# A change to a kernel

A Trainium2 kernel in raw Bass. Each change is traced through the code before it is run; then its result is given, and at the end why.

## The inputs

The reference program's inputs, by name, type and shape:

~~~text
x: float32 [2, 512, 1024]
pos_BxS: int32 [2, 512]
ctx_1024: float32 [2, 1024, 256]
L0_attn_scales_q: float32 [8, 4096]
L0_attn_scales_k: float32 [8, 1024]
L0_attn_scales_v: float32 [8, 1024]
L0_attn_scales_o: float32 [32, 1024]
L0_attn_qw_q: int32 [1024, 4096]
L0_attn_qw_k: int32 [1024, 1024]
L0_attn_qw_v: int32 [1024, 1024]
L0_attn_qw_o: int32 [4096, 1024]
L0_xattn_attn_read_w: float32 [256, 3, 4]
L0_xattn_attn_read_g: float32 [768]
L0_xattn_attn_read_b: float32 [768]
L0_xattn_qkv_w: float32 [3, 256, 256]
L0_xattn_attn_wod_w: float32 [264, 256]
L0_xattn_attn_wab_w: float32 [112, 256]
L0_xattn_attn_wab_b: float32 [112]
L0_xattn_attn_du_w: float32 [256, 8]
L0_xattn_attn_du_b: float32 [256]
L0_xattn_mlp_read_w: float32 [256, 2, 4]
L0_xattn_mlp_read_g: float32 [512]
L0_xattn_mlp_read_b: float32 [512]
L0_xattn_mlp_wod_w: float32 [264, 1024]
L0_xattn_mlp_wab_w: float32 [112, 1024]
L0_xattn_mlp_wab_b: float32 [112]
L0_xattn_mlp_du_w: float32 [256, 8]
L0_xattn_mlp_du_b: float32 [256]
L0_ffn_qweight: int32 [8, 1024, 32]
L0_ffn_lut4: float32 [1024, 16]
L0_ffn_lut8: float32 [1024, 256]
L0_ffn_bias: float32 [1024]
~~~

## The kernel

This version passes the check below. Parts that the changes do not touch are left out, as marked.

~~~python
from contextlib import ExitStack
import numpy as np
import concourse.bass as bass
from concourse import mybir
F32 = mybir.dt.float32
F32R = mybir.dt.float32r
BF16 = mybir.dt.bfloat16
I32 = mybir.dt.int32
ALU = mybir.AluOpType
ACT = mybir.ActivationFunctionType
AX = mybir.AxisListType
P = 128
B, S, D = 2, 512, 1024
TOK = B * S
NT = TOK // P
KT = D // P
# ... lines 17 to 45 left out
        self.before, self.each = before, each
# ... lines 47 to 51 left out
        def _(pool):
            for s in sems:
                pool.sem_clear(s)
# ... lines 55 to 58 left out
    def sb(name, shape, dt=F32, c=ctx):
        return c.enter_context(nc.sbuf_tensor(name, shape, dt))
    def sem(name):
        return ctx.enter_context(nc.semaphore(name))
    acc = sb("acc", [P, KT, TOK])
    ident = sb("ident", [P, P])
# ... lines 65 to 68 left out
        mask = sb("mask", [P, P], BF16, att)
        eps = sb("eps", [P, 1], F32, att)
# ... lines 71 to 73 left out
def layernorm_in(nc, a, acc, zT_hi, zT_lo, ident, ident_bf, mask, eps):
    x_t = a["x"].rearrange("b (t p) d -> (b t) p d", p=P)
    with ExitStack() as ctx:
        def sb(name, shape, dt=F32):
            return ctx.enter_context(nc.sbuf_tensor(name, shape, dt))
        used = []
        def sem(name):
            used.append(ctx.enter_context(nc.semaphore(name)))
            return used[-1]
# ... lines 83 to 89 left out
        pt = ctx.enter_context(nc.psum_tensor("ln_pt", [P, 4, 512], F32))
        loaded = [sem(f"ln_loaded{i}") for i in range(NT)]
        made, var_ready, sd_ready = sem("ln_made"), sem("ln_var"), sem("ln_sd_ready")
        chain, z_ready, turned, hi_done, lo_done = (sem(f"ln_{n}") for n in
                                                    ("chain", "z_ready", "turned", "hi", "lo"))
        ctx.callback(lambda: retire(nc, used))
        block = ctx.enter_context(nc.Block())
        @block.sync
        def _(sp):
            for i in range(NT):
                sp.dma_start(x[:, i, :], x_t[i]).then_inc(loaded[i], 16)
        @block.gpsimd
        def _(pool):
            pool.memset(ident[:], 1.0).then_inc(made, 1)
            pool.memset(mask[:], 0.0).then_inc(made, 1)
            pool.memset(eps[:], LN_EPS).then_inc(made, 1)
            pool.wait_ge(made, 3)
            pool.affine_select(out=ident[:], in_=ident[:], compare_op=ALU.is_equal, fill=0.0, base=0,
                               pattern=[[-1, P]], channel_multiplier=1).then_inc(made, 1)
            pool.affine_select(out=mask[:], in_=mask[:], compare_op=ALU.is_ge, fill=MASKED, base=0,
                               pattern=[[1, P]], channel_multiplier=-1).then_inc(made, 1)
            pool.wait_ge(made, 5)
            pool.tensor_copy(ident_bf[:], ident[:]).then_inc(made, 1)
            pool.memset(acc[:], 0.0).then_inc(made, 1)
# ... lines 114 to 116 left out
            def link(ins):
                n[0] += 1
                ins.then_inc(chain, 1)
                dve.wait_ge(chain, n[0])
# ... lines 121 to 168 left out
        def _(pe):
            pe.wait_ge(made, 4)
            for i in range(NT):
                pe.wait_ge(z_ready, i + 1)
                for h in range(2):
                    u = 2 * i + h
                    if u >= 4:
                        pe.wait_ge(lo_done, u - 3)
                    for k in range(4):
                        c = (4 * h + k) * P
                        ins = pe.transpose(pt[:, u % 4, k * P:(k + 1) * P], z[:, i % 2, c:c + P], ident[:])
                    ins.then_inc(turned, 1)
def attention_loop(nc, a, acc, zT_hi, zT_lo, ident, ident_bf, mask):
    with ExitStack() as ctx:
        def sb(name, shape, dt=F32):
            return ctx.enter_context(nc.sbuf_tensor(name, shape, dt))
        def psum(name, shape):
            return ctx.enter_context(nc.psum_tensor(name, shape, F32))
        used = []
        def sem(name):
            used.append(ctx.enter_context(nc.semaphore(name)))
            return used[-1]
# ... lines 191 to 202 left out
        total, inv_total = sb("total", [P, len(TILES)]), sb("inv_total", [P, len(TILES)])
        pj = [psum(f"pj{i}", [P, TOK]) for i in range(2)]
        ps = [psum(f"ps{i}", [P, S]) for i in range(2)]
        pt = psum("pt", [P, S])
# ... lines 207 to 252 left out
        block = ctx.enter_context(nc.Block())
# ... lines 254 to 625 left out
XH, XC = 256, 4
IC = XH // P
XNH, XHD = 16, 16
RH, HS = 16, 16
DR = 8
M = 1024
MT = M // P
N_B, N_SKIP, N_A = RH * (XC - 1), RH, RH * (XC - 1)
C_DL, C_B, C_SKIP, C_A = XH, XH + DR, XH + DR + N_B, XH + DR + N_B + N_SKIP
OD = C_A + N_A
SP = N_A + XH
# ... lines 637 to 642 left out
class Chain:
    def __init__(self, eng, sem):
        self.eng, self.sem, self.n = eng, sem, 0
    def __call__(self, ins):
        self.n += 1
        ins.then_inc(self.sem, 1)
        self.eng.wait_ge(self.sem, self.n)
def scope(nc, ctx):
    def sb(name, shape, dt=F32):
        return ctx.enter_context(nc.sbuf_tensor(name, shape, dt))
    def psum(name, shape, dt=F32):
        return ctx.enter_context(nc.psum_tensor(name, shape, dt))
    def sem(name):
        return ctx.enter_context(nc.semaphore(name))
# ... lines 657 to 664 left out
def residual_norm(nc, a, acc, ident, eps, x1, h):
    x_t = a["x"].rearrange("b (t p) d -> (b t) p d", p=P)
    with ExitStack() as ctx:
        sb, psum, sem = scope(nc, ctx)
        st, mv = sb("r_st", [P, NT, 2, 6]), sb("r_mv", [P, NT, 2])
        sd, r, t = sb("r_sd", [P, NT]), sb("r_r", [P, NT]), sb("r_t", [P, NT])
        pt = [psum(f"r_pt{i}", [P, D]) for i in range(2)]
        loaded = [sem(f"r_loaded{i}") for i in range(NT)]
        chain, turned, added, var_ready, sd_ready, done = (sem(f"r_{n}") for n in (
            "chain", "turned", "added", "var", "sd", "done"))
        block = ctx.enter_context(nc.Block())
        @block.sync
        def _(sp):
            for i in range(NT):
                sp.dma_start(x1[:, i, :], x_t[i]).then_inc(loaded[i], 16)
        @block.tensor
        def _(pe):
            for i in range(NT):
                if i >= 2:
                    pe.wait_ge(added, i - 1)
                for k in range(KT):
                    ins = pe.transpose(pt[i % 2][:, k * P:(k + 1) * P], acc[:, k, i * P:(i + 1) * P], ident[:])
                ins.then_inc(turned, 1)
        @block.scalar
        def _(act):
            for i in range(NT):
                act.wait_ge(var_ready, i + 1)
                act.activation(sd[:, i:i + 1], mv[:, i, 1:2], ACT.Sqrt, bias=eps[:]).then_inc(sd_ready, 1)
        @block.vector
        def _(dve):
            link = Chain(dve, chain)
            def finish(i):
# ... lines 697 to 699 left out
                dve.tensor_scalar(h[:, i, :], x1[:, i, :], mv[:, i, 0:1], t[:, c],
                                  ALU.subtract, ALU.mult).then_inc(done, 1)
            for i in range(NT):
                dve.wait_ge(loaded[i], 16)
                dve.wait_ge(turned, i + 1)
                dve.tensor_tensor(x1[:, i, :], pt[i % 2][:], x1[:, i, :], ALU.add).then_inc(added, 1)
                dve.wait_ge(added, i + 1)
                dve.bn_stats(st[:, i, 0, :], x1[:, i, 0:512])
                link(dve.bn_stats(st[:, i, 1, :], x1[:, i, 512:1024]))
                dve.bn_aggr(mv[:, i, :], st[:, i].rearrange("p h s -> p (h s)")).then_inc(var_ready, 1)
# ... lines 710 to 716 stand in the diff
        wbd = sb(name + "wbd", [P, KT, n_out, 32])
        hT = [sb(f"{name}hT{i}", [P, D]) for i in range(2)]
        yn = [sb(f"{name}yn{i}", [P, n_out * XH]) for i in range(2)]
        st, mv = sb(name + "st", [P, NT, n_out, 6]), sb(name + "mv", [P, NT, n_out, 2])
        sd, r, t = (sb(name + n, [P, NT, n_out]) for n in ("sd", "r", "t"))
        p_h = [psum(f"{name}ph{i}", [P, 512]) for i in range(2)]
        p_y = [psum(f"{name}py{i}", [P, 2, 512]) for i in range(2)]
        p_t = [psum(f"{name}pt{i}", [P, 512]) for i in range(2)]
        made, moved, chain, ht, hc, ydone, var_ready, sd_ready, yn_done, yt, yc = (sem(name + n) for n in (
            "made", "moved", "chain", "ht", "hc", "ydone", "var", "sdr", "yn_done", "yt", "yc"))
        block = ctx.enter_context(nc.Block())
        nb = n_out * IC
        def y_view(i, o):
            return p_y[i % 2][:, :, 0:4 * W].rearrange(
                "p b (k o j) -> p b k o j", o=n_out, j=32)[:, :, :, o, :]
        @block.gpsimd
        def _(pool):
            for k in range(KT):
                ins = pool.tensor_tensor(
# ... lines 736 to 749 stand in the diff
        def _(pe):
# ... lines 751 to 759 left out
            def products(i):
                pe.wait_ge(hc, 2 * i + 2)
                if i >= 2:
                    pe.wait_ge(yn_done, n_out * (i - 1))
# ... lines 764 to 766 left out
                                    start=True, stop=True)
# ... lines 768 to 775 stand in the diff
                        continue
                    if i:
                        pe.wait_ge(yc, nb * (i - 1) + n1)
                    for n in range(n0, n1):
# ... lines 780 to 787 stand in the diff
                products(i)
# ... lines 789 to 794 left out
        def _(dve):
            link = Chain(dve, chain)
            def finish(i):
# ... lines 798 to 801 left out
                for o in range(n_out):
                    dve.tensor_scalar(yn[i % 2][:, o * XH:(o + 1) * XH].rearrange("p (b k j) -> p b k j", b=2, j=32),
                                      y_view(i, o), mv[:, i, o, 0:1], t[:, i, o:o + 1],
                                      ALU.subtract, ALU.mult).then_inc(yn_done, 1)
            for i in range(NT):
                dve.wait_ge(ydone, i + 1)
                for o in range(n_out):
                    ins = dve.bn_stats(st[:, i, o, :], y_view(i, o))
                link(ins)
                for o in range(n_out):
                    ins = dve.bn_aggr(mv[:, i, o, :], st[:, i, o, :])
# ... lines 813 to 820 stand in the diff
            def copy_h(i):
# ... lines 822 to 826 left out
            def root(i):
                act.wait_ge(var_ready, i + 1)
                act.activation(sd[:, i], mv[:, i, :, 1], ACT.Sqrt, bias=eps[:]).then_inc(sd_ready, 1)
            def copy_y(i):
                for n in range(nb):
# ... lines 832 to 839 stand in the diff
                    copy_h(i + 1)
# ... lines 841 to 844 left out
def rope_angles(nc, pos, inv, qkvT, swapT, cos_r, sin_r):
    with ExitStack() as ctx:
        sb, psum, sem = scope(nc, ctx)
# ... lines 848 to 851 left out
        chain, ready, trig = sem("a_chain"), sem("a_ready"), sem("a_trig")
        block = ctx.enter_context(nc.Block())
        @block.gpsimd
        def _(pool):
            for ic in range(IC):
                w = qkvT[:, ic, 0:2 * XH].rearrange("p (n a e) -> p n a e", a=2, e=8)
                ws = swapT[:, ic].rearrange("p (n a e) -> p n a e", a=2, e=8)
                for h in range(2):
                    pool.tensor_copy(ws[:, :, h, :], w[:, :, 1 - h, :])
# ... lines 861 to 890 left out
        def _(act):
            act.wait_ge(ready, 1)
            act.activation(ang_sin[:], red[:, 0], ACT.Sin).then_inc(trig, 1)
            act.activation(ang_cos[:], red[:, 1], ACT.Sin).then_inc(trig, 1)
GH = 4
NG = B * XNH // GH
# ... lines 897 to 908 left out
ROUNDS = [(0, c, w) for c in range(2) for w in range(2)] + [(1, c, w) for c in range(2) for w in range(2)]
LATER = {STEP + 1: 4, STEP + 3: 5, 2 * STEP + 1: 6, 2 * STEP + 3: 7}
END = STEP * NG + OUT_TURN
def cross_attention(nc, inT, qkvT, swapT, cos_r, sin_r, mask, ident, ident_r, ident_bf, ring, o_all, kept):
    scale = XHD ** -0.5
    with ExitStack() as ctx:
        sb, psum, sem = scope(nc, ctx)
# ... lines 916 to 931 left out
        p_w, p_t = psum("x_pw", [P, S]), psum("x_pt", [P, S])
# ... lines 933 to 937 left out
        stored = [sem(f"x_stored{r}") for r in range(len(ROUNDS))]
        loaded = [sem(f"x_loaded{g}") for g in range(NG)]
        block = ctx.enter_context(nc.Block())
# ... lines 941 to 957 left out
            def load(g):
                b, hg = group(g)
                c = hg // 2
                for w, t in enumerate((hq, hk)):
                    sp.wait_ge(stored[ROUNDS.index((b, c, w))], 32)
                    for n in range(4):
                        part = n // 2 if w == 0 else n % 2
                        f = hg * GH * XHD
                        src = kept[w, part, f:f + GH * XHD, b * S:(b + 1) * S].rearrange("(j r) t -> r j t", r=XHD)
                        sp.dma_start(t[g % RING][n * XHD:(n + 1) * XHD].bitcast(F32), src).then_inc(loaded[g], 16)
# ... lines 968 to 981 left out
            def add(r):
                pool.wait_ge(prod1, r + 1)
                pool.wait_ge(prod2, r + 1)
                if r:
                    pool.wait_ge(lo_done, r)
                pool.tensor_tensor(y[:], t1[:], t2[:], ALU.add).then_inc(y_done, 1)
# ... lines 988 to 1184 left out
        def _(act):
# ... lines 1186 to 1229 left out
            for t in range(END):
                for g in range(NG):
# ... lines 1232 to 1235 left out
                        exponential(g, at - 1 - S_FROM)
                    if at - 1 in PV_FROM and PV_FROM[at - 1] == 2:
# ... lines 1238 to 1244 stand in the diff
        e = sb(name + "e", [P, NT, SP])
        sp_ = sb(name + "sp", [P, NT, SP])
        dlT = sb(name + "dlT", [DR, 2, P])
        if src is not None:
# ... lines 1249 to 1276 stand in the diff
                sp.dma_start(dst, from_dram).then_inc(fetched, 16)
            if fetch or prefetch:
                sp.wait_ge(fetched, 16 * (len(fetch) + len(prefetch)))
        @block.tensor
        def _(pe):
            def turn(i):
                if i >= 2:
                    pe.wait_ge(sc_, i - 1)
                for c in range(IC):
                    ins = pe.transpose(p_t[i % 2][:, c * P:(c + 1) * P], src[:, i, c * P:(c + 1) * P], ident[:])
                ins.then_inc(st_, 1)
# ... lines 1288 to 1301 left out
            def delta(i):
# ... lines 1303 to 1306 left out
                pe.matmul(p_d[i % 2][:, 0:XH], ones[:], du_b[:], start=False, stop=True).then_inc(dd, 1)
            if src is not None:
                turn(0)
            for i in range(NT + 2):
                if src is not None and i + 1 < NT:
# ... lines 1312 to 1319 stand in the diff
                    delta(i - 2)
        @block.scalar
        def _(act):
            for i in range(NT + 3):
# ... lines 1324 to 1335 left out
                        act.wait_ge(dd, i - 3)
                    act.activation(dlT[:, (i - 2) % 2, :], p_l[0:DR, 0:P], ACT.Copy).then_inc(dl_c, 1)
# ... lines 1338 to 1343 stand in the diff
            act.wait_ge(abs_done, 1)
            act.activation(e[:], e[:], ACT.Exp, scale=-1.0).then_inc(e1, 1)
            act.wait_ge(e1, 1)
            act.activation(e[:], e[:], ACT.Ln, bias=1.0).then_inc(l1, 1)
            for i in range(NT):
                act.wait_ge(da, i + 1)
                act.activation(ab[i % 2][:], ab[i % 2][:], ACT.Exp, scale=-1.0).then_inc(ex, 1)
# ... lines 1351 to 1361 stand in the diff
            dve.wait_ge(sp_done, 1)
            link(dve.tensor_scalar(nb_[:], sp_[:, :, 0:N_A], SSM_EPS, -1.0, ALU.add, ALU.mult))
            link(dve.reciprocal(rb[:], nb_[:]))
            link(dve.tensor_tensor(nb_[:], rb[:], od[:, :, C_B:C_B + N_B], ALU.mult))
            def rate(i):
# ... lines 1367 to 1369 left out
                dve.tensor_tensor(ab[i % 2][:].rearrange("p (s r) c -> p s r c", r=RH),
                                  sp_[:, i, N_A:SP].rearrange("p (s r) -> p s r", r=RH).unsqueeze(3).to_broadcast([P, HS, RH, 3]),
                                  sp_[:, i, 0:N_A].rearrange("p (r c) -> p r c", c=3).unsqueeze(1).to_broadcast([P, HS, RH, 3]),
                                  ALU.mult).then_inc(da, 1)
            def update(i):
                j = i % 2
# ... lines 1376 to 1389 stand in the diff
                    rate(i + 1)
# ... lines 1391 to 1398 stand in the diff
                hv = h[:, i].rearrange("p (n c) -> p n c", c=XC)
                if i >= 2:
                    pool.wait_ge(poolc, 2 * (i - 1))
                pool.tensor_tensor(sk[j][:].rearrange("p (s r) -> p s r", r=RH),
                                   sp_[:, i, N_A:SP].rearrange("p (s r) -> p s r", r=RH),
                                   od[:, i, C_SKIP:C_SKIP + N_SKIP].unsqueeze(1).to_broadcast([P, HS, RH]),
                                   ALU.mult).then_inc(sk1, 1)
# ... lines 1406 to 1412 left out
                pool.tensor_tensor(ha[j], hv[:, :, 0:3], ab[j][:], ALU.mult).then_inc(ha_done, 1)
def mlp(nc, inT, wT, yT, deq, fT):
    with ExitStack() as ctx:
        sb, psum, sem = scope(nc, ctx)
        sg = [sb(f"m_sg{i}", [P, S]) for i in range(2)]
        p_g = [psum(f"m_g{i}", [P, S]) for i in range(3)]
        p_u = [psum(f"m_u{i}", [P, S]) for i in range(3)]
        done, silu, mul = sem("m_done"), sem("m_silu"), sem("m_mul")
# ... lines 1421 to 1441 stand in the diff
                    for ic in range(IC):
# ... lines 1443 to 1468 stand in the diff
        z = [sb(f"f_z{i}", [P, D]) for i in range(2)]
        st, mv = sb("f_st", [P, NT, 2, 6]), sb("f_mv", [P, NT, 2])
        sd, r, t = sb("f_sd", [P, NT]), sb("f_r", [P, NT]), sb("f_t", [P, NT])
        pt = [psum(f"f_pt{i}", [P, 512]) for i in range(4)]
        chain, added, var_ready, sd_ready, z_ready, turned, copied = (sem(f"f_{n}") for n in (
            "chain", "added", "var", "sdr", "z_ready", "turned", "copied"))
        block = ctx.enter_context(nc.Block())
        @block.gpsimd
        def _(pool):
            for i in range(NT):
                pool.tensor_tensor(x1[:, i, :], x1[:, i, :], h[:, i, :], ALU.add).then_inc(added, 1)
# ... lines 1480 to 1499 left out
        def _(act):
            for i in range(NT + 1):
                if i < NT:
                    act.wait_ge(var_ready, i + 1)
                    act.activation(sd[:, i:i + 1], mv[:, i, 1:2], ACT.Sqrt, bias=eps[:]).then_inc(sd_ready, 1)
                if i:
                    for g in range(2):
                        u = 2 * (i - 1) + g
                        act.wait_ge(turned, u + 1)
                        act.activation(zT[:, 4 * g:4 * g + 4, (i - 1) * P:i * P],
                                       pt[u % 4][:].rearrange("p (k c) -> p k c", c=P), ACT.Copy).then_inc(copied, 1)
        @block.tensor
        def _(pe):
            for i in range(NT):
                pe.wait_ge(z_ready, i + 1)
                for g in range(2):
                    u = 2 * i + g
                    if u >= 4:
                        pe.wait_ge(copied, u - 3)
                    for k in range(4):
# ... lines 1520 to 1597 stand in the diff
                pe.wait_ge(self.copied, u)
            for k in range(4):
# ... lines 1600 to 1657 stand in the diff
        made, done, loaded = sem("c_made"), sem("c_done"), sem("c_loaded")
        block = ctx.enter_context(nc.Block())
        @block.sync
        def _(sp):
            for dst, src in loads:
                sp.dma_start(dst, src).then_inc(loaded, 16)
            sp.wait_ge(loaded, 16 * len(loads))
        @block.gpsimd
        def _(pool):
# ... lines 1667 to 1669 left out
            pool.wait_ge(made, 4)
            pool.affine_select(out=mask[:], in_=mask[:], compare_op=ALU.is_ge, fill=-MASKED, base=0,
                               pattern=[[1, P]], channel_multiplier=-1)
            pool.affine_select(out=half_mask[:], in_=half_mask[:], compare_op=ALU.is_ge, fill=0.0, base=0,
                               pattern=[[-XC, 32]], channel_multiplier=1).then_inc(made, 1)
            pool.wait_ge(made, 5)
            pool.affine_select(out=half_mask[:], in_=half_mask[:], compare_op=ALU.is_ge, fill=0.0, base=XC - 1,
                               pattern=[[XC, 32]], channel_multiplier=-1).then_inc(done, 1)
# ... lines 1678 to 1683 stand in the diff
        block = ctx.enter_context(nc.Block())
        @block.sync
        def _(sp):
            for dst, src in pairs:
                sp.dma_start(dst, src).then_inc(s, 16)
            sp.wait_ge(s, 16 * len(pairs))
def program(nc, a, out):
    with ExitStack() as keep:
        sb, psum, sem = scope(nc, keep)
        acc, ident, ident_bf = attention_program(nc, keep, a)
        h = sb("h", [P, NT, D])
        deq = Dequantiser(nc, keep, a, ident)
        ident_r, eps, mask = sb("ident_r", [P, P], F32R), sb("eps2", [P, 1]), sb("mask2", [P, P], BF16)
        half_mask, ones = sb("half_mask", [P, 32]), sb("ones", [1, P])
        rw1, g1, b1 = sb("rw1", [P, KT * 3]), sb("g1", [P, 3 * IC]), sb("b1", [P, 3 * IC])
        rw2, g2, b2 = sb("rw2", [P, KT * 2]), sb("g2", [P, 2 * IC]), sb("b2", [P, 2 * IC])
        o_all = acc[:, 3 * IC:, :].rearrange("p a (b s) -> p (a b) s", s=XH)
        with ExitStack() as xat:
            sbx, _, _ = scope(nc, xat)
            qkvT, swapT = sbx("qkvT", [P, IC, 3 * XH]), sbx("swapT", [P, IC, 2 * XH])
            pos, inv = sbx("pos", [P, NT], I32), sbx("inv", [P, 8])
# ... lines 1705 to 1711 stand in the diff
            x1_kept = nc.dram_tensor("x1_kept", [P, NT, D], F32, kind="Internal").ap()
            qk_kept = nc.dram_tensor("qk_kept", [2, 2, XH, TOK], F32, kind="Internal").ap()
            with ExitStack() as rd:
# ... lines 1715 to 1722 stand in the diff
        fT = sb("fT", [P, KT, D])
        odT1, bias1, duT1, dub1 = (sb("odT1", [P, IC, OD]), sb("bias1", [1, OD]), sb("duT1", [DR, XH]),
                                   sb("dub1", [1, XH]))
        bias2, duT2, dub2 = sb("bias2", [1, OD]), sb("duT2", [DR, XH]), sb("dub2", [1, XH])
        load(nc, "l4", [(odT1[:], a["odT1"]), (bias1[:], a["bias1"]),
                            (duT1[:], a["duT1"]), (dub1[:], a["dub1"]), (bias2[:], a["bias2"]),
                            (duT2[:], a["duT2"]), (dub2[:], a["dub2"])])
        odT2 = sb("odT2", [P, MT, OD])
# ... lines 1731 to 1752 stand in the diff
    r = {"x": c(inputs["x"])}
# ... lines 1754 to 1780 left out
    inv = (1.0 / 10000.0 ** (np.arange(0, HD, 2, dtype=np.float32) / np.float32(HD))).astype(np.float32)
# ... lines 1782 to 1788 left out
            "inv": np.tile(freq, (P, 1))}
# ... lines 1790 to 1801 left out
~~~

## The check

Each version is built for the chip and then run in the instruction-level simulator with its race detector on. The run must end, and the outputs must be finite and agree with the reference within bounds. A version can fail by a data race, a semaphore race, a deadlock, NaN or inf, wrong values, a read of memory that it has not written, or a refusal by the build. The simulator fills memory that was never written with NaN and refuses most reads of bytes that still belong to an earlier tile. The race detector takes semaphore waits and drains, with what follows from them, as order. Queue order serves between TensorE's matmuls and transposes, except in the row-tile case below; on another engine it does not order a compute instruction's write after an earlier compute instruction's read, whatever the distance. It also counts as data races, when nothing orders them, two engines on one PSUM bank and 32-partition quadrant, reads included; two matmuls from different row tiles of one tiling mode into one bank and quadrant; and two Pool instructions in which different Q7 cores both read or both write the same 16 partitions, the cores being counted from each operand's start partition. A wait on an engine's compute instruction covers its earlier compute instructions. Most reads of SBUF or PSUM bytes last written under another tensor's name are refused, padding included.

## Change 1, to the kernel above

~~~diff
--- before.py
+++ after.py
@@ -710,7 +710,7 @@
                 if i:
                     finish(i - 1)
             finish(NT - 1)
-def rat_read(nc, name, h, rw, gam, bet, n_out, ident, eps, half_mask, inT, deq, turn_o, make_o, fT=None, spill=()):
+def rat_read(nc, name, h, rw, gam, bet, n_out, ident, eps, half_mask, inT, spill=()):
     W = n_out * 32
     with ExitStack() as ctx:
         sb, psum, sem = scope(nc, ctx)
@@ -736,14 +736,10 @@
                     wbd[:, k], rw[:, k * n_out:(k + 1) * n_out].unsqueeze(2).to_broadcast([P, n_out, 32]),
                     half_mask[:].unsqueeze(1).to_broadcast([P, n_out, 32]), ALU.mult)
             ins.then_inc(made, 1)
-            for o in make_o:
-                deq.add(pool, o)
         @block.sync
         def _(sp):
-            deq.load(sp, make_o[0])
             for dst, src in spill:
                 sp.dma_start(dst, src).then_inc(moved, 16)
-            deq.load(sp, make_o[1])
             if spill:
                 sp.wait_ge(moved, 16 * len(spill))
         @block.tensor
@@ -768,8 +764,6 @@
                 ins.then_inc(ydone, 1)
             def turn_y(i):
                 pe.wait_ge(yn_done, n_out * (i + 1))
-                if i == 0 and turn_o:
-                    pe.wait_ge(deq.copied, 2 * (turn_o[-1] + 1))
                 for b in range(2):
                     n0, n1 = (0, min(4, nb)) if b == 0 else (4, nb)
                     if n1 <= n0:
@@ -780,8 +774,6 @@
                         ins = pe.transpose(p_t[b][:, (n - n0) * P:(n - n0 + 1) * P],
                                            yn[i % 2][:, n * P:(n + 1) * P], ident[:])
                         ins.then_inc(yt, 1)
-            for o in turn_o:
-                deq.turn(pe, o, p_t[0])
             pe.wait_ge(made, 1)
             turn_h(0)
             for i in range(NT):
@@ -813,8 +805,6 @@
                 ins.then_inc(var_ready, 1)
                 if i:
                     finish(i - 1)
-                for n in range(4 * i, 4 * i + 4):
-                    deq.pick(dve, make_o[n // 16], n % 16)
             finish(NT - 1)
         @block.scalar
         def _(act):
@@ -832,8 +822,6 @@
                     act.wait_ge(yt, nb * i + min(4 * (n // 4) + 4, nb))
                     act.activation(inT[:, n, i * P:(i + 1) * P], p_t[n // 4][:, (n % 4) * P:(n % 4 + 1) * P],
                                    ACT.Identity, bias=bet[:, n:n + 1], scale=gam[:, n:n + 1]).then_inc(yc, 1)
-            for o in turn_o:
-                deq.copy(act, o, p_t[0], fT)
             copy_h(0)
             for i in range(NT):
                 if i + 1 < NT:
@@ -1238,7 +1226,7 @@
                         copy_out(g)
                 if t - 2 in LATER:
                     high(LATER[t - 2])
-def rat_write(nc, name, h, srcT, n_k, odT, bias_row, duT, du_b, ones, ident, src=None, fetch=(), prefetch=(), deq=None, turn_o=(), make_o=(), fT=None, ha=None):
+def rat_write(nc, name, h, srcT, n_k, odT, bias_row, duT, du_b, ones, ident, src=None, fetch=(), prefetch=(), deq=None, quarters=(), ha=None, bb=None):
     with ExitStack() as ctx:
         sb, psum, sem = scope(nc, ctx)
         od = sb(name + "od", [P, NT, OD + XH])
@@ -1249,28 +1237,26 @@
             sT = sb(name + "sT", [P, 2, IC, P])
         nb_, rb = sb(name + "nb", [P, NT, N_A]), sb(name + "rb", [P, NT, N_A])
         ab = [sb(f"{name}ab{i}", [P, XH, 3]) for i in range(2)]
-        bb = [sb(f"{name}bb{i}", [P, XH, 3]) for i in range(2)]
+        bb = bb or [sb(f"{name}bb{i}", [P, XH, 3])[:] for i in range(2)]
         ha = ha or [sb(f"{name}ha{i}", [P, XH, 3])[:] for i in range(2)]
         sk = [sb(f"{name}sk{i}", [P, XH]) for i in range(2)]
         p_o = [psum(f"{name}po{i}", [P, 512]) for i in range(2)]
         p_d = [psum(f"{name}pd{i}", [P, 512]) for i in range(2)]
         p_t = [psum(f"{name}pt{i}", [P, 512]) for i in range(2)]
         p_l = psum(name + "pl", [P, 512])
-        p_w = psum(name + "pw", [P, 512])
         st_, sc_, od_done, od_copied, dl_t, dl_c, dd, dc = (sem(name + n) for n in (
             "st", "sc", "od_d", "od_c", "dl_t", "dl_c", "dd", "dc"))
         abs_done, e1, l1, sp_done, da, ex, b_done, ha_done, sk1, new3, chain, poolc = (sem(name + n) for n in (
             "abs", "e1", "l1", "sp_d", "da", "ex", "b_d", "ha_d", "sk1", "new3", "chain", "poolc"))
         fetched = sem(name + "fetched")
+        flat = sp_[:].rearrange("p t s -> p (t s)")
+        deq.borrow([flat[:, n * HALF:(n + 1) * HALF] for n in range(4)]
+                   + [t.rearrange("p n c -> p (n c)")[:, 0:HALF] for t in (ab[0][:], ab[1][:], *bb, *ha)])
         block = ctx.enter_context(nc.Block())
         @block.sync
         def _(sp):
-            for o in make_o[:1]:
-                deq.load(sp, o)
             for dst, from_dram in prefetch:
                 sp.dma_start(dst, from_dram).then_inc(fetched, 16)
-            for o in make_o[1:]:
-                deq.load(sp, o)
             if fetch:
                 sp.wait_ge(od_done, NT)
             for dst, from_dram in fetch:
@@ -1312,8 +1298,6 @@
                     turn(i + 1)
                 if i < NT:
                     main(i)
-                for o in turn_o[i:i + 1]:
-                    deq.turn(pe, o, p_w)
                 if 1 <= i <= NT:
                     low(i - 1)
                 if i >= 2:
@@ -1338,6 +1322,8 @@
                 if i >= 3:
                     act.wait_ge(dd, i - 2)
                     act.activation(od[:, i - 3, OD:OD + XH], p_d[(i - 3) % 2][:, 0:XH], ACT.Copy).then_inc(dc, 1)
+                for q in quarters[i:i + 1]:
+                    deq.blend(act, q)
             act.wait_ge(dc, NT)
             x = od[:, :, C_A:C_A + SP]
             act.activation(e[:], x, ACT.Abs).then_inc(abs_done, 1)
@@ -1351,11 +1337,9 @@
         @block.vector
         def _(dve):
             link = Chain(dve, chain)
-            for o in turn_o:
-                deq.copy_by_vector(dve, o, p_w, fT)
-            for o in make_o:
-                for v in range(16):
-                    deq.pick(dve, o, v)
+            for q in quarters:
+                deq.merge(dve, q, q < quarters[-1] - 1)
+            dve.wait_ge(deq.merged, 7 * (quarters[-1] // QUARTERS + 1))
             dve.wait_ge(l1, 1)
             dve.scalar_tensor_tensor(out=sp_[:], in0=od[:, :, C_A:C_A + SP], scalar=0.0, in1=e[:],
                                      op0=ALU.max, op1=ALU.add).then_inc(sp_done, 1)
@@ -1376,14 +1360,14 @@
                 hv = h[:, i].rearrange("p (n c) -> p n c", c=XC)
                 out = od[:, i, 0:XH]
                 dve.wait_ge(ex, i + 1)
-                dve.scalar_tensor_tensor(out=bb[j][:].rearrange("p (s r) c -> p s (r c)", r=RH),
+                dve.scalar_tensor_tensor(out=bb[j].rearrange("p (s r) c -> p s (r c)", r=RH),
                                          in0=ab[j][:].rearrange("p (s r) c -> p s (r c)", r=RH), scalar=1.0,
                                          in1=nb_[:, i, :].unsqueeze(1).to_broadcast([P, HS, N_A]),
                                          op0=ALU.subtract, op1=ALU.mult).then_inc(b_done, 1)
                 dve.wait_ge(b_done, i + 1)
-                link(dve.tensor_tensor(bb[j][:], bb[j][:], out.unsqueeze(2).to_broadcast([P, XH, 3]), ALU.mult))
+                link(dve.tensor_tensor(bb[j], bb[j], out.unsqueeze(2).to_broadcast([P, XH, 3]), ALU.mult))
                 dve.wait_ge(ha_done, i + 1)
-                dve.tensor_tensor(hv[:, :, 0:3], ha[j], bb[j][:], ALU.add).then_inc(new3, 1)
+                dve.tensor_tensor(hv[:, :, 0:3], ha[j], bb[j], ALU.add).then_inc(new3, 1)
             rate(0)
             for i in range(NT):
                 if i + 1 < NT:
@@ -1391,8 +1375,6 @@
                 update(i)
         @block.gpsimd
         def _(pool):
-            for o in make_o:
-                deq.add(pool, o)
             pool.wait_ge(sp_done, 1)
             for i in range(NT):
                 j = i % 2
@@ -1421,21 +1403,12 @@
         p_w = psum("m_pw", [P, 512])
         block = ctx.enter_context(nc.Block())
         steps = [(b, m) for b in range(B) for m in range(MT)]
-        @block.sync
-        def _(sp):
-            deq.load(sp, KT - 2)
-            deq.load(sp, KT - 1)
-        @block.gpsimd
-        def _(pool):
-            deq.add(pool, KT - 2)
-            deq.add(pool, KT - 1)
+        turn_at = {1: 0, 9: 1, 14: 2}
         @block.tensor
         def _(pe):
-            deq.turn(pe, KT - 4, p_w)
-            deq.turn(pe, KT - 3, p_w)
             for n, (b, m) in enumerate(steps):
-                if n == 12:
-                    deq.turn(pe, KT - 2, p_w)
+                if n in turn_at:
+                    deq.turn(pe, turn_at[n], p_w)
                 if n >= 3:
                     pe.wait_ge(mul, n - 2)
                 for g, dst in enumerate((p_g, p_u)):
@@ -1443,26 +1416,26 @@
                         ins = pe.matmul(dst[n % 3][:], wT[:, g, ic, m * P:(m + 1) * P],
                                         inT[:, g * IC + ic, b * S:(b + 1) * S], start=ic == 0, stop=ic == IC - 1)
                 ins.then_inc(done, 1)
-            deq.turn(pe, KT - 1, p_w)
+            deq.turn(pe, 3, p_w)
         @block.scalar
         def _(act):
-            deq.copy(act, KT - 4, p_w, fT)
-            deq.copy(act, KT - 3, p_w, fT)
             for n in range(len(steps)):
-                if n == 12:
-                    deq.copy(act, KT - 2, p_w, fT)
+                if n in turn_at:
+                    deq.copy(act, turn_at[n], p_w, fT)
                 act.wait_ge(done, n + 1)
                 if n >= 2:
                     act.wait_ge(mul, n - 1)
                 act.activation(sg[n % 2][:], p_g[n % 3][:], ACT.Silu).then_inc(silu, 1)
-            deq.copy(act, KT - 1, p_w, fT)
+                for q in range(mlp_quarter(n), mlp_quarter(n + 1)):
+                    deq.blend(act, q)
+            deq.copy(act, 3, p_w, fT)
         @block.vector
         def _(dve):
             for n, (b, m) in enumerate(steps):
                 dve.wait_ge(silu, n + 1)
                 dve.tensor_tensor(yT[:, m, b * S:(b + 1) * S], p_u[n % 3][:], sg[n % 2][:], ALU.mult).then_inc(mul, 1)
-                for v in (2 * (n % 8), 2 * (n % 8) + 1):
-                    deq.pick(dve, KT - 2 + n // 8, v)
+                for q in range(mlp_quarter(n), mlp_quarter(n + 1)):
+                    deq.merge(dve, q)
 def final_norm(nc, x1, h, ident, eps, zT):
     with ExitStack() as ctx:
         sb, psum, sem = scope(nc, ctx)
@@ -1520,78 +1493,106 @@
                         c = (4 * g + k) * P
                         ins = pe.transpose(pt[u % 4][:, k * P:(k + 1) * P], z[i % 2][:, c:c + P], ident[:])
                     ins.then_inc(turned, 1)
+HALF = D // 2
+QUARTERS = 4
+Q_W1, Q_MLP, Q_W2, Q_FFN, Q_END = 0, 8, 32, 40, 64
+FFN_STEPS = 7
+def ffn_quarter(u):
+    return Q_FFN + (Q_END - Q_FFN) * u // FFN_STEPS
+def mlp_quarter(n):
+    return Q_MLP + (Q_W2 - Q_MLP) * n // (2 * MT)
 class Dequantiser:
     def __init__(self, nc, ctx, a, ident):
         sb, psum, sem = scope(nc, ctx)
         self.a, self.ident = a, ident
-        self.planes = sb("d_planes", [P, 4, 32], I32)
-        self.lut = sb("d_lut", [P, 16])
-        self.sh_r, self.sh_j = sb("d_shr", [P, 4], I32), sb("d_shj", [P, 8], I32)
-        self.x = sb("d_x", [P, 4, 4, 32], I32)
-        self.nib = sb("d_nib", [P, 4, 32], I32)
-        self.code = self.picks = None
+        self.planes = sb("d_planes", [P, KT, 4, 32], I32)
+        self.lut, self.step = sb("d_lut", [P, KT, 16]), sb("d_step", [P, KT, 8])
+        self.shift, self.one, self.bit = (sb(f"d_{n}", [P, 32], I32) for n in ("shift", "one", "bit"))
         self.w = [sb(f"d_w{i}", [P, D])[:] for i in range(2)]
-        self.loaded, self.made, self.chain, self.picked, self.summed, self.turned, self.copied = (
-            sem(f"d_{n}") for n in ("loaded", "made", "chain", "picked", "summed", "turned", "copied"))
-        self.link = None
+        self.low = self.mask = self.part = self.pair = None
+        self.made, self.bits, self.low_done, self.mask_done, self.blended, self.merged, self.turned, self.copied = (
+            sem(f"d_{n}") for n in ("made", "bits", "low", "mask", "blended", "merged", "turned", "copied"))
+    def borrow(self, tiles):
+        self.low = [t.bitcast(I32) for t in tiles[0:2]]
+        self.mask = [t.bitcast(I32) for t in tiles[2:5]]
+        self.part, self.pair = tiles[5:8], tiles[8:10]
     def use(self, name, ctx, nc):
         sb, _, _ = scope(nc, ctx)
-        self.code = sb(name + "code", [P, D], I32)[:]
-        self.picks = [sb(f"{name}pick{i}", [P, D])[:] for i in range(2)]
-    def borrow(self, tiles):
-        self.code, self.picks = tiles[0].bitcast(I32), tiles[1:3]
+        self.borrow([sb(f"{name}t{i}", [P, HALF])[:] for i in range(10)])
+    def loads(self):
+        return [(self.planes[:, o], self.a["planes"][o]) for o in range(KT)] + [
+            (self.lut[:, o], self.a["lut4"][o]) for o in range(KT)]
     def make_shifts(self, pool):
-        pool.iota(self.sh_r[:], pattern=[[1, 4]], base=0, channel_multiplier=0).then_inc(self.made, 1)
-        pool.iota(self.sh_j[:], pattern=[[4, 8]], base=0, channel_multiplier=0).then_inc(self.made, 1)
-    def load(self, sp, o):
-        if o:
-            sp.wait_ge(self.picked, 16 * o)
-        sp.dma_start(self.planes[:], self.a["planes"][o]).then_inc(self.loaded, 16)
-        sp.dma_start(self.lut[:], self.a["lut4"][o]).then_inc(self.loaded, 16)
-    def codes(self, dve, o):
-        if o == 0:
-            dve.wait_ge(self.made, 2)
-        if self.link is None:
-            self.link = Chain(dve, self.chain)
-        link = self.link
-        link.eng = dve
-        x, planes, nib, code = self.x, self.planes, self.nib, self.code
-        dve.wait_ge(self.loaded, 32 * (o + 1))
-        link(dve.tensor_tensor(x[:], planes[:].unsqueeze(2).to_broadcast([P, 4, 4, 32]),
-                               self.sh_r[:].unsqueeze(1).unsqueeze(3).to_broadcast([P, 4, 4, 32]),
-                               ALU.logical_shift_right))
-        for p_ in range(4):
-            ins = dve.tensor_scalar(x[:, p_], x[:, p_], 0x11111111, p_, ALU.bitwise_and, ALU.logical_shift_left)
-        link(ins)
-        dve.tensor_tensor(x[:, 0], x[:, 0], x[:, 1], ALU.bitwise_or)
-        link(dve.tensor_tensor(x[:, 2], x[:, 2], x[:, 3], ALU.bitwise_or))
-        link(dve.tensor_tensor(nib[:], x[:, 0], x[:, 2], ALU.bitwise_or))
-        link(dve.tensor_tensor(code.rearrange("p (w j r) -> p w j r", j=8, r=4),
-                               nib[:].rearrange("p r w -> p w r").unsqueeze(2).to_broadcast([P, 32, 8, 4]),
-                               self.sh_j[:].unsqueeze(1).unsqueeze(3).to_broadcast([P, 32, 8, 4]),
-                               ALU.logical_shift_right))
-        link(dve.tensor_scalar(code, code, 15, None, ALU.bitwise_and))
-    def pick(self, dve, o, v):
-        if v == 0:
-            self.codes(dve, o)
-            if o >= 2:
-                dve.wait_ge(self.turned, 2 * (o - 1))
-        if v >= 3:
-            dve.wait_ge(self.summed, 15 * o + v - 2)
-        elif v in (1, 2) and o:
-            dve.wait_ge(self.summed, 15 * o)
-        dst = self.w[o % 2] if v == 0 else self.picks[v % 2]
-        dve.tensor_scalar(dst, self.code, float(v), self.lut[:, v:v + 1], ALU.is_equal,
-                          ALU.mult).then_inc(self.picked, 1)
-    def add(self, pool, o):
-        w = self.w[o % 2]
-        for v in range(1, 16):
-            pool.wait_ge(self.picked, 16 * o + v + 1)
-            if v > 1:
-                pool.wait_ge(self.summed, 15 * o + v - 1)
-            pool.tensor_tensor(w, w, self.picks[v % 2], ALU.add).then_inc(self.summed, 1)
+        pool.iota(self.shift[:], pattern=[[1, 32]], base=0, channel_multiplier=0).then_inc(self.made, 1)
+        pool.iota(self.one[:], pattern=[[0, 32]], base=1, channel_multiplier=0).then_inc(self.made, 1)
+    def make_steps(self, dve):
+        dve.wait_ge(self.made, 2)
+        dve.tensor_tensor(self.bit[:], self.one[:], self.shift[:], ALU.logical_shift_left).then_inc(self.made, 1)
+        pairs = self.lut[:].rearrange("p o (k t) -> p o k t", t=2)
+        dve.tensor_tensor(self.step[:], pairs[:, :, :, 1], pairs[:, :, :, 0], ALU.subtract).then_inc(self.made, 1)
+        dve.wait_ge(self.made, 4)
+    def words(self, h, plane):
+        return self.planes[:, h // 2, plane, 16 * (h % 2):16 * (h % 2) + 16].unsqueeze(2).to_broadcast([P, 16, 32])
+    def sum_of(self, h):
+        return self.w[h // 2 % 2][:, HALF * (h % 2):HALF * (h % 2 + 1)]
+    def low_bit(self, dve, h):
+        t = self.low[h % 2]
+        if h >= 2:
+            dve.wait_ge(self.blended, 8 * (h - 1))
+        dve.tensor_tensor(t.rearrange("p (w b) -> p w b", b=32), self.words(h, 0),
+                          self.shift[:].unsqueeze(1).to_broadcast([P, 16, 32]),
+                          ALU.logical_shift_right).then_inc(self.bits, 1)
+        dve.wait_ge(self.bits, h + 1)
+        dve.tensor_scalar(t, t, 1, None, ALU.bitwise_and).then_inc(self.low_done, 1)
+    def high_bits(self, dve, h):
+        if h:
+            dve.wait_ge(self.merged, 7 * h)
+        for n in range(3):
+            dve.tensor_tensor(self.mask[n].rearrange("p (w b) -> p w b", b=32), self.words(h, n + 1),
+                              self.bit[:].unsqueeze(1).to_broadcast([P, 16, 32]),
+                              ALU.bitwise_and).then_inc(self.mask_done, 1)
+        dve.wait_ge(self.mask_done, 3 * (h + 1))
+    def blend(self, act, q):
+        h, pair = q // QUARTERS, q % QUARTERS
+        o = h // 2
+        if pair == 0:
+            act.wait_ge(self.low_done, h + 1)
+            if o >= 2 and h % 2 == 0:
+                act.wait_ge(self.turned, 2 * (o - 1))
+        for t in range(2):
+            k = 2 * pair + t
+            if t == 0 and pair and h:
+                act.wait_ge(self.merged, 7 * (h - 1) + (0, 3, 7, 6)[pair])
+            if t == 1 and pair < 2 and h:
+                act.wait_ge(self.merged, 7 * (h - 1) + 4 + pair)
+            if t == 1 and pair >= 2:
+                act.wait_ge(self.merged, 7 * h + pair - 1)
+            dst = self.pair[pair % 2] if t else (self.part[pair - 1] if pair else self.sum_of(h))
+            act.activation(dst, self.low[h % 2], ACT.Identity, bias=self.lut[:, o, 2 * k:2 * k + 1],
+                           scale=self.step[:, o, k:k + 1]).then_inc(self.blended, 1)
+    def keep(self, dve, dst, mask, src):
+        dve.copy_predicated(dst, mask, src).then_inc(self.merged, 1)
+    def merge(self, dve, q, more=True):
+        h, pair = q // QUARTERS, q % QUARTERS
+        total, part = self.sum_of(h), self.part
+        if pair == 0:
+            if h == 0:
+                self.low_bit(dve, 0)
+            self.high_bits(dve, h)
+        dve.wait_ge(self.blended, 8 * h + 2 * pair + 2)
+        self.keep(dve, part[pair - 1] if pair else total, self.mask[0], self.pair[pair % 2])
+        if pair == 1:
+            dve.wait_ge(self.merged, 7 * h + 2)
+            self.keep(dve, total, self.mask[1], part[0])
+        if pair == 2 and more:
+            self.low_bit(dve, h + 1)
+        if pair == 3:
+            dve.wait_ge(self.merged, 7 * h + 5)
+            self.keep(dve, part[1], self.mask[1], part[2])
+            dve.wait_ge(self.merged, 7 * h + 6)
+            self.keep(dve, total, self.mask[2], part[1])
     def turn(self, pe, o, pt):
-        pe.wait_ge(self.summed, 15 * (o + 1))
+        pe.wait_ge(self.merged, 14 * (o + 1))
         for g in range(2):
             u = 2 * o + g
             if u:
@@ -1600,58 +1601,74 @@
                 c = (4 * g + k) * P
                 ins = pe.transpose(pt[:, k * P:(k + 1) * P], self.w[o % 2][:, c:c + P], self.ident[:])
             ins.then_inc(self.turned, 1)
-    def copy_by_vector(self, dve, o, pt, fT):
-        for g in range(2):
-            dve.wait_ge(self.turned, 2 * o + g + 1)
-            dve.tensor_copy(fT[:, 4 * g:4 * g + 4, o * P:(o + 1) * P],
-                            pt[:].rearrange("p (k c) -> p k c", c=P)).then_inc(self.copied, 1)
     def copy(self, act, o, pt, fT):
         for g in range(2):
             act.wait_ge(self.turned, 2 * o + g + 1)
             act.activation(fT[:, 4 * g:4 * g + 4, o * P:(o + 1) * P],
                            pt[:].rearrange("p (k c) -> p k c", c=P), ACT.Copy).then_inc(self.copied, 1)
-def feed_forward(nc, zT, fT, x1, bias, out):
+def feed_forward(nc, zT, fT, x1, bias, out, deq):
     out_t = out.rearrange("b (t p) d -> (b t) p d", p=P)
     with ExitStack() as ctx:
         sb, psum, sem = scope(nc, ctx)
         po = [psum(f"o_p{i}", [P, 512]) for i in range(4)]
-        res = [sb(f"o_r{i}", [P, D]) for i in range(2)]
+        p_w = psum("o_pw", [P, 512])
+        res = [sb(f"o_r{i}", [P, 512]) for i in range(4)]
         xb, done, added = sem("o_xb"), sem("o_done"), sem("o_added")
-        stored = [sem(f"o_stored{i}") for i in range(2)]
+        stored = [sem(f"o_stored{i}") for i in range(4)]
+        deq.use("do_", ctx, nc)
         block = ctx.enter_context(nc.Block())
+        UNITS = 2 * NT
+        turn_at = {1: 4, 4: 5, 7: 6, NT: 7}
         @block.gpsimd
         def _(pool):
             for i in range(NT):
                 pool.tensor_tensor(x1[:, i, :], x1[:, i, :], bias[:], ALU.add).then_inc(xb, 1)
         @block.tensor
         def _(pe):
-            for i in range(NT):
-                for g in range(2):
-                    u = 2 * i + g
-                    if u >= 4:
-                        pe.wait_ge(added, u - 3)
-                    for k in range(KT):
-                        ins = pe.matmul(po[u % 4][:], zT[:, k, i * P:(i + 1) * P], fT[:, k, g * 512:(g + 1) * 512],
-                                        start=k == 0, stop=k == KT - 1)
-                    ins.then_inc(done, 1)
+            for u in range(UNITS):
+                g, i = u // NT, u % NT
+                if u in turn_at:
+                    deq.turn(pe, turn_at[u], p_w)
+                if u == NT:
+                    pe.wait_ge(deq.copied, 2 * KT)
+                if u >= 4:
+                    pe.wait_ge(added, u - 3)
+                if u == 0:
+                    pe.wait_ge(deq.copied, 2 * 4)
+                for k in range(KT):
+                    ins = pe.matmul(po[u % 4][:], zT[:, k, i * P:(i + 1) * P], fT[:, k, g * 512:(g + 1) * 512],
+                                    start=k == 0, stop=k == KT - 1)
+                ins.then_inc(done, 1)
         @block.vector
         def _(dve):
-            for i in range(NT):
-                dve.wait_ge(xb, i + 1)
-                if i >= 2:
-                    dve.wait_ge(stored[i % 2], 16 * (i // 2))
-                for g in range(2):
-                    u = 2 * i + g
-                    dve.wait_ge(done, u + 1)
-                    dve.tensor_tensor(res[i % 2][:, g * 512:(g + 1) * 512], po[u % 4][:],
-                                      x1[:, i, g * 512:(g + 1) * 512], ALU.add).then_inc(added, 1)
+            for u in range(UNITS):
+                g, i = u // NT, u % NT
+                if u < NT:
+                    dve.wait_ge(xb, i + 1)
+                if u < FFN_STEPS:
+                    for q in range(ffn_quarter(u), ffn_quarter(u + 1)):
+                        deq.merge(dve, q, q < QUARTERS * 2 * KT - QUARTERS)
+                if u >= 4:
+                    dve.wait_ge(stored[u % 4], 16 * (u // 4))
+                dve.wait_ge(done, u + 1)
+                dve.tensor_tensor(res[u % 4][:], po[u % 4][:], x1[:, i, g * 512:(g + 1) * 512],
+                                  ALU.add).then_inc(added, 1)
+        @block.scalar
+        def _(act):
+            for u in range(NT + 1):
+                if u in turn_at:
+                    deq.copy(act, turn_at[u], p_w, fT)
+                if u < FFN_STEPS:
+                    for q in range(ffn_quarter(u), ffn_quarter(u + 1)):
+                        deq.blend(act, q)
         @block.sync
         def _(sp):
-            for i in range(NT):
-                sp.wait_ge(added, 2 * i + 2)
-                sp.dma_start(out_t[i], res[i % 2][:]).then_inc(stored[i % 2], 16)
-            for i in range(2):
-                sp.wait_ge(stored[i], 16 * (NT // 2))
+            for u in range(UNITS):
+                g, i = u // NT, u % NT
+                sp.wait_ge(added, u + 1)
+                sp.dma_start(out_t[i][:, g * 512:(g + 1) * 512], res[u % 4][:]).then_inc(stored[u % 4], 16)
+            for i in range(4):
+                sp.wait_ge(stored[i], 16 * (UNITS // 4))
 def make_constants(nc, ident, ident_r, eps, mask, half_mask, ones, deq, loads):
     with ExitStack() as ctx:
         sb, psum, sem = scope(nc, ctx)
@@ -1678,6 +1695,8 @@
         @block.vector
         def _(dve):
             dve.tensor_copy(ident_r[:], ident[:])
+            dve.wait_ge(loaded, 16 * len(loads))
+            deq.make_steps(dve)
 def load(nc, name, pairs):
     with ExitStack() as ctx:
         s = ctx.enter_context(nc.semaphore(name))
@@ -1705,7 +1724,7 @@
             cos_r, sin_r = sbx("cos_r", [P, NT, P]), sbx("sin_r", [P, NT, P])
             first = [(rw1[:], a["rw1"]), (g1[:], a["g1"]), (b1[:], a["b1"]), (rw2[:], a["rw2"]),
                             (g2[:], a["g2"]), (b2[:], a["b2"]), (qkvT[:], a["qkvT"]),
-                            (pos[:], a["pos"]), (inv[:], a["inv"])]
+                            (pos[:], a["pos"]), (inv[:], a["inv"])] + deq.loads()
             make_constants(nc, ident, ident_r, eps, mask, half_mask, ones, deq, first)
             rope_angles(nc, pos, inv, qkvT, swapT, cos_r, sin_r)
             inT = acc[:, 0:3 * IC, :]
@@ -1715,8 +1734,7 @@
                 sbr, _, _ = scope(nc, rd)
                 x1 = sbr("x1", [P, NT, D])
                 residual_norm(nc, a, acc, ident, eps, x1, h)
-                deq.use("d1_", rd, nc)
-                rat_read(nc, "r1", h, rw1, g1, b1, 3, ident, eps, half_mask, inT, deq, (), (0, 1),
+                rat_read(nc, "r1", h, rw1, g1, b1, 3, ident, eps, half_mask, inT,
                          spill=[(x1_kept, x1[:])])
             ring = [sbx(f"x_ring{i}", [P, 2, GH, S], F32R) for i in range(2)]
             cross_attention(nc, inT, qkvT, swapT, cos_r, sin_r, mask, ident, ident_r, ident_bf, ring, o_all, qk_kept)
@@ -1731,22 +1749,23 @@
         ml = ExitStack()
         sbm, _, _ = scope(nc, ml)
         wT = sbm("mlp_w", [P, 2, IC, M])
-        deq.borrow([acc[:, k, :] for k in range(3)])
         rat_write(nc, "w1", h, None, IC, odT1, bias1, duT1, dub1, ones, ident, src=o_all,
-                  prefetch=[(wT[:], a["mlp_wT"]), (odT2[:], a["odT2"])], deq=deq, turn_o=(0, 1), make_o=(2, 3), fT=fT,
-                  ha=[acc[:, 3 + i, 0:3 * XH].rearrange("p (n c) -> p n c", c=3) for i in range(2)])
+                  prefetch=[(wT[:], a["mlp_wT"]), (odT2[:], a["odT2"])], deq=deq, quarters=range(Q_W1, Q_MLP),
+                  ha=[acc[:, i, 0:3 * XH].rearrange("p (n c) -> p n c", c=3) for i in range(2)],
+                  bb=[acc[:, 2 + i, 0:3 * XH].rearrange("p (n c) -> p n c", c=3) for i in range(2)])
         with ml:
             inT2 = sbm("inT2", [P, 2 * IC, TOK])
             deq.use("dm_", ml, nc)
-            rat_read(nc, "r2", h, rw2, g2, b2, 2, ident, eps, half_mask, inT2, deq, (2, 3), (4, 5), fT)
+            rat_read(nc, "r2", h, rw2, g2, b2, 2, ident, eps, half_mask, inT2)
             mlp(nc, inT2, wT, acc, deq, fT)
         bias = sb("bias", [P, D])
         x1 = acc
         rat_write(nc, "w2", h, acc, MT, odT2, bias2, duT2, dub2, ones, ident,
-                  fetch=[(x1[:], x1_kept), (bias[:], a["bias"].partition_broadcast(P))])
+                  fetch=[(x1[:], x1_kept), (bias[:], a["bias"].partition_broadcast(P))],
+                  deq=deq, quarters=range(Q_W2, Q_FFN))
         zT = sb("zT", [P, KT, TOK])
         final_norm(nc, x1, h, ident, eps, zT)
-        feed_forward(nc, zT, fT, x1, bias, out)
+        feed_forward(nc, zT, fT, x1, bias, out, deq)
 def arrange(inputs):
     def c(x):
         return np.ascontiguousarray(x)
~~~

### Trace

1. Hunks in order.
 - `rat_read` loses `deq`, `turn_o`, `make_o`, `fT`, and with them every `deq` call on Pool, SP, PE, DVE and ACT.
 - `rat_write` gains `quarters` and `bb`, loses `p_w`, lends parts of `sp_`, `ab`, `bb` and `ha` through `deq.borrow`, calls `deq.blend` on ACT and `deq.merge` on DVE, and loses the `deq` loads, turns, copies and adds.
 - `mlp` loses its SP and Pool blocks. Turns move to steps 1, 9, 14 and the end, and quarters 8 to 31 are spread over 16 steps.
 - `Dequantiser` is rewritten: new tiles `planes`, `lut`, `step`, `shift`, `one`, `bit`; semaphores `bits`, `low_done`, `mask_done`, `blended`, `merged`.
 - `feed_forward` goes half by half over 16 units, with `p_w`, four `res` tiles, four `stored` semaphores and its own `deq.use`.
 - `make_constants` adds `deq.make_steps`. `program` adds `deq.loads()` to the first loads, rearranges `ha`/`bb` over `acc`, and drops `d1_`.

2. `rat_read`: the removed wait `pe.wait_ge(deq.copied, 2 * (turn_o[-1] + 1))` kept `turn_y` from overwriting `p_t[0]` before `deq.copy` had read it, and that reader is removed as well. SP keeps the `moved` wait for the spill. No remaining line waits on a removed increment.

3. Constants: are `bit` and `step` written before use? `make_steps` waits `made` 2, which only the two iotas can raise before DVE itself adds. It then writes `bit` and `step` (counts 3 and 4) and waits 4. `dve.wait_ge(loaded, 16 * len(loads))` needs the whole total, so all `lut` and `planes` bytes have landed. The call to `make_shifts` would stand in omitted Pool lines, so it is not shown. The output of `step`, [P,8,8], matches the `pairs` slices.

4. `w1` tiles: `flat` has 8 * 304 = 2432 elements and four halves take 2048. `ab`, `bb` and `ha` rows hold 768, cut to 512. `low` is flat 0 and 1; `mask` is flat 2, flat 3 and `ab[0]`; `part` is `ab[1]`, `bb[0]`, `bb[1]`; `pair` is `ha[0]`, `ha[1]`. `ha` and `bb` use `acc` rows 0 to 3, while `o_all` is rows 6 and 7. No overlap with `src`.

5. `w1`, half 0. DVE at q=0: `if h == 0: self.low_bit(dve, 0)` gives `bits` 1, `low_done` 1. `high_bits` gives `mask_done` 3. DVE then waits `blended` 2. ACT at i=0 waits `low_done` 1, passes, and blends `total` and `pair[0]`, giving `blended` 2. DVE merges: `merged` 1. q=1: `blended` 4, `merged` 2 and, after its wait, 3. q=2: `blended` 6, `merged` 4. Then `if pair == 2 and more` runs `low_bit(dve, 1)`, since `more` is 2 < 6: `low_done` 2. q=3: `merged` 5, 6, 7, each dependent keep behind a wait.

6. Could ACT overwrite a tile that DVE still reads? `part[0]` was last read by merge 3, and the table entry for pair 1 is 3. `part[1]` was last read by merge 7, and entry 7 covers it. `part[2]` was last read by merge 6, and entry 6 covers it. `pair[0]` in the next half waits for merge 4, `pair[1]` for merge 5; within a half, pairs 2 and 3 wait for `7 * h + 1` and `7 * h + 2`. All of these reuse waits fit the readers.

7. `w1`, half 1: q=4 waits `merged` 7, and ACT waits `low_done` 2, which q=2 supplied. q=6 is pair 2. `quarters[-1]` is 7, so `more` is `6 < 7 - 1`, false, and `low_bit(dve, 2)` is not issued. q=7 ends with `blended` 16, `merged` 14. `dve.wait_ge(deq.merged, 7 * (7 // 4 + 1))` is 14 and passes. DVE has also waited `blended` 16, so ACT's reads of `low` are over before `sp_` is written. Final counts: `low_done` 2, `mask_done` 6.

8. Who then makes the low bits of half 2? `deq.use("dm_", ml, nc)` only replaces the tiles. `mlp` at n=0: `mlp_quarter(0)` is 8, `mlp_quarter(1)` is 8 + 24 // 16 = 9, so q=8 with h=2, pair=0. On DVE, `merge(dve, 8)` enters `if pair == 0`, but `if h == 0` is false, so no `low_bit`. `high_bits(2)` waits `merged` 14, passes, makes three masks and waits `mask_done` 9. Then DVE stops at `dve.wait_ge(self.blended, 8 * 2 + 0 + 2)`, 18 against 16.

9. ACT at n=0: `done` 1 arrives, silu runs, then `blend(act, 8)` issues `act.wait_ge(self.low_done, h + 1)`, which is 3 against 2. Can anything else raise `low_done`? Its only increment is in `low_bit`, called only from `merge`, at h == 0 or at pair 2. The next pair 2 on DVE is q=10, behind the `blended` 18 wait. So ACT waits for DVE, and DVE for ACT.

10. Does PE supply a way out? At n=1 `deq.turn(pe, 0, p_w)` needs `merged` 14 and passes, giving `turned` 1 for the first half. Its second half needs a copy by ACT, which is stuck. Nothing on PE increments `low_done` or `blended`. The cycle does not depend on the schedule.

11. Remaining places. At q=30 in `mlp`, `more` defaults true, so `low_bit(dve, 8)` would write a `dm_` tile, yet `w2` calls `deq.borrow` and its blend would read `sp_` bytes that this phase never wrote. That is a second fault, but after the stop. In `w2`, q=38 has `more` 38 < 38, false, so half 10 lacks its low bits in `feed_forward` just as half 2 does.

12. Space: `feed_forward` gains 20 KiB of tiles. `acc`, `h`, `fT`, `zT` are 131072 bytes; `odT1`, `odT2` 15040; bias and du rows about 7100; `bias` 4096; `res` 8192; `do_` 20480; `w` 8192; `planes` 4096; the rest about 3500. That is near 202 thousand of about 212,800, so it fits. PSUM there is five banks; `mlp` keeps seven.

13. Weighing: the certain fault met first is the missing `low_bit` for half 2 at the start of `mlp`. ACT holds on `low_done` 3 and DVE on `blended` 18, with no other incrementer. The unwritten read in `w2` comes later and should not be reached. Nothing printed before `mlp` shows a race. The forecast is a hang.

Verdict before the run: it deadlocks (chance of passing: 3 in 100).

### Result

The version deadlocked.

~~~text
DeadlockException: Deadlock detected!
simulate(): machine quiescent with 61 timeline(s) still parked — deadlock:
  core 0 I-26702: parked on SemWait { wait: SyncWait { sync_type: semaphore, id: 153, ant_name: Some("d_copied"), wait_mode: sem_ge_imm, wait_value: Some(1), wait_reg: None }, receive_overhead_ns: 29 }
  core 0 I-26817: parked on SemWait { wait: SyncWait { sync_type: semaphore, id: 148, ant_name: Some("d_low"), wait_mode: sem_ge_imm, wait_value: Some(3), wait_reg: None }, receive_overhead_ns: 8 }
[cut]
~~~

## Trying a fix

Steps 8 and 9 found this: `d_low` waits for 3, `d_copied` 1 follows as in step 10, and the rest is cut. Each phase must make its first half's low bits itself; by step 11 `mlp` must also stop before half 8.

~~~diff
--- before.py
+++ after.py
@@ -1436,5 +1436,5 @@
                 dve.tensor_tensor(yT[:, m, b * S:(b + 1) * S], p_u[n % 3][:], sg[n % 2][:], ALU.mult).then_inc(mul, 1)
                 for q in range(mlp_quarter(n), mlp_quarter(n + 1)):
-                    deq.merge(dve, q)
+                    deq.merge(dve, q, q < Q_W2 - QUARTERS)
 def final_norm(nc, x1, h, ident, eps, zT):
     with ExitStack() as ctx:
@@ -1577,6 +1577,6 @@
         total, part = self.sum_of(h), self.part
         if pair == 0:
-            if h == 0:
-                self.low_bit(dve, 0)
+            if q in (Q_W1, Q_MLP, Q_W2, Q_FFN):
+                self.low_bit(dve, h)
             self.high_bits(dve, h)
         dve.wait_ge(self.blended, 8 * h + 2 * pair + 2)
~~~

Halves 0, 2, 8 and 10 now get their low bits at quarter 0 of a phase, in that phase's own tiles; the lookahead stops at halves 1, 7, 9 and 15. So each half is made once, and `bits` and `low_done` still reach h + 1. The turns at 1, 4, 7 and 8 in `feed_forward` find their merges done. No tile is added. The remaining risk is a race or wrong value in phases not yet run. A pass is likely. Chance of passing: 84 in 100.

The patched version passed the check.

The pass confirms that each phase can make its first half's low bits itself, and the patched version was not run on a chip. The patch cures the fault. It drops only the lookahead from half 7 to half 8, whose tile `w2` would not have used. The `mlp` edit was not tested alone. The default `more=True` in `merge` now serves no printed call.

## Why change 1 failed

The rule comes from the code: where `more` is false the next half's low bits are left undone, so the phase that starts with that half has to make them. Before the change `pick` called `self.codes(dve, o)` at every `v == 0`, so no codes had to be made ahead across a phase border.

A chip would hang as well: the waits are unsatisfiable by the program, which the Trainium skill's page on debugging hangs lists as a cause. Not run.

The trace in hindsight. Steps 7 to 9 decided it, and they hold. Step 10 also foresaw the parked PE wait. Step 3 rested on omitted Pool lines for the call of `make_shifts`; the stop in `mlp` makes it likely that `made` was raised.

Step 11's later faults were never reached in the failing run. The patched version has neither: `q < Q_W2 - QUARTERS` is false at q=30, so no early `low_bit` goes to a `dm_` tile about to be replaced, and q=32 and q=40 each make their own.

To carry over. When work that prepares one item ahead is spread over several stages with borrowed buffers, run the indices across each stage border. Check that exactly one call prepares the first item of the next stage, and that it writes the buffers which that stage uses.
